# A change to a kernel

A Trainium2 kernel in raw Bass. Each change is traced through the code before it is run; then its result is given, and at the end why.

## The inputs

From the reference program:

~~~python
kernel_name = 'mk_early_fusion_d4_tok_img1024_r4_9e746f'
~~~

The reference program's inputs, by name, type and shape:

~~~text
x: float32 [16, 3, 96, 96]
txt: float32 [16, 77, 256]
L0_tok_W1: float32 [768, 256]
L0_tok_b1: float32 [256]
L0_tok_W2: float32 [256, 256]
L0_tok_b2: float32 [256]
L0_attn_W_dt: float32 [256, 256]
L0_attn_b_dt: float32 [256]
L0_attn_W_B: float32 [16, 256]
L0_attn_W_C: float32 [16, 256]
L0_attn_D_param: float32 [256]
L0_attn_A_log: float32 [256, 16]
L0_attn_gamma: float32 [256]
L0_attn_beta: float32 [256]
L0_ffn_gate_w: float32 [15, 256]
L0_ffn_fc1_w: float32 [15, 512, 256]
L0_ffn_fc1_b: float32 [15, 512]
L0_ffn_geglu_mult: float32 [15, 256]
L0_ffn_fc2_w: float32 [15, 256, 256]
L0_ffn_fc2_b: float32 [15, 256]
L0_ffn_s_fc1_w: float32 [1024, 256]
L0_ffn_s_fc1_b: float32 [1024]
L0_ffn_s_geglu_mult: float32 [512]
L0_ffn_s_fc2_w: float32 [256, 512]
L0_ffn_s_fc2_b: float32 [256]
L1_attn_W_f: float32 [768, 256]
L1_attn_b_f: float32 [768]
L1_attn_W_down: float32 [256, 384]
L1_ffn_W_fc: float32 [1024, 256]
L1_ffn_ln_w: float32 [1024]
L1_ffn_ln_b: float32 [1024]
L1_ffn_W_proj: float32 [256, 1024]
L2_attn_W_theta: float32 [64, 256]
L2_attn_W_phi: float32 [64, 256]
L2_attn_W_g: float32 [256, 256]
L2_ffn_w_gate: float32 [1024, 256]
L2_ffn_w_up: float32 [1024, 256]
L2_ffn_w_down: float32 [256, 1024]
L3_attn_params: float32 [16, 136]
L3_attn_Wv: float32 [256, 256]
L3_attn_bv: float32 [256]
L3_attn_Wo: float32 [256, 256]
L3_attn_bo: float32 [256]
L3_ffn_w_router: float32 [256, 8]
L3_ffn_w1: float32 [8, 256, 1024]
L3_ffn_b1: float32 [8, 1024]
L3_ffn_w2: float32 [8, 1024, 256]
L3_ffn_b2: float32 [8, 256]
~~~

## The kernel

This version passes the check below. Parts that the changes do not touch are left out, as marked.

~~~python
import numpy as np
import concourse.bass as bass
from concourse import mybir
from contextlib import ExitStack
F32 = mybir.dt.float32
F16 = mybir.dt.float16
I32 = mybir.dt.int32
U32 = mybir.dt.uint32
ALU = mybir.AluOpType
ACT = mybir.ActivationFunctionType
AX = mybir.AxisListType
NB = 16
L = 113
LP = 36
D = 256
KC = D // 128
GB = 4
NG = NB // GB
GT = GB * L
T = NB * L
WS = 64.0
ROWS = ((0, 112), (112, 1))
EPS = 1e-5
def wait_alone(eng, core, sem, value):
    if not isinstance(value, int):
        value = eng.to_reg(value)
    eng.wait_ge(core.gate, 1)
    eng.wait_ge(sem, value)
# ... lines 29 to 31 left out
    def step(self, ins):
        ins.then_inc(self.sem, 1)
        self.n += 1
        self.eng.wait_ge(self.sem, self.base + self.n)
# ... lines 36 to 41 left out
    def sb(self, name, shape, dt=F32):
        return self.ctx.enter_context(self.nc.sbuf_tensor(f"{self.name}_{name}", shape, dt))
# ... lines 44 to 59 left out
def split_weights(st, core, loads, again=()):
# ... lines 61 to 84 left out
    def sb(self, name, shape, dt=F32):
        return self.ctx.enter_context(self.nc.sbuf_tensor(name, shape, dt, side="right"))
# ... lines 87 to 97 left out
    def high(self, act, n):
        act.wait_ge(self.landed[n], 16)
        act.activation(self.loads[n][2], self.buf[n][:], ACT.Copy, scale=WS).then_inc(self.hi_done, 1)
    def low(self, dve, n):
        dve.wait_ge(self.hi_done, n + 1)
        dve.scalar_tensor_tensor(self.loads[n][3], self.buf[n][:], WS, self.loads[n][2], ALU.mult, ALU.subtract)
# ... lines 104 to 129 left out
        dram, out, scale = self.mats[i]
# ... lines 131 to 151 left out
class SharedWeights:
    FC = 4
    def __init__(self, early):
        FC = self.FC
        self.s1_hi, self.s1_lo = (early.sb(f"shared_{n}", [128, KC, 2 * FC * 128], F16) for n in ("s1_hi", "s1_lo"))
        self.s2_hi, self.s2_lo = (early.sb(f"shared_{n}", [128, FC, D], F16) for n in ("s2_hi", "s2_lo"))
        self.b1 = early.sb("shared_b1", [128, 2 * FC])
        self.b2_hi, self.b2_lo = early.sb("shared_b2_hi", [1, D], F16), early.sb("shared_b2_lo", [1, D], F16)
class GruWeights:
    EC = 3
    def __init__(self, early):
        EC = self.EC
# ... lines 164 to 166 left out
class GeluWeights:
    FC, HF = 8, 1024
# ... lines 169 to 177 left out
class GluWeights:
    FC, HF = 8, 1024
# ... lines 180 to 329 left out
def mm3(pe, out, w_hi, w_lo, x_hi, x_lo, start, stop):
    pe.matmul(out, w_hi, x_hi, start=start, stop=False)
    pe.matmul(out, w_hi, x_lo, start=False, stop=False)
    return pe.matmul(out, w_lo, x_hi, start=False, stop=stop)
# ... lines 334 to 349 left out
def stage_tokens(nc, core, d, m):
    PC = 6
# ... lines 352 to 355 left out
        w1_hi, w1_lo = st.sb("w1_hi", [128, PC, D], F16), st.sb("w1_lo", [128, PC, D], F16)
        w2_hi, w2_lo = st.sb("w2_hi", [128, KC, D], F16), st.sb("w2_lo", [128, KC, D], F16)
        b2_hi, b2_lo = st.sb("b2_hi", [1, D], F16), st.sb("b2_lo", [1, D], F16)
        b1 = st.sb("b1", [128, KC])
# ... lines 360 to 413 left out
                def step(at):
                    copy_tokens(at)
                    mw.low(dve, at)
# ... lines 417 to 472 left out
def stage_features(nc, core, name, src, affine=None, full=None, rows=None):
    with Stage(nc, name) as st:
# ... lines 475 to 484 left out
        with nc.Block() as block:
# ... lines 486 to 522 left out
            def _(act):
                for i in range(NG // 2):
                    for u in range(2):
                        for c in range(KC):
                            cols = bass.ds(i * (2 * GT) + u * GT, GT)
                            act.wait_ge(tp_ready, i * 4 + (u * KC + c + 1))
                            if affine is not None:
                                act.activation(core.xt_hi[:, c, cols], tp[u][c][:, 0:GT], ACT.Identity,
                                               bias=affine[1][:, c:c + 1],
                                               scale=affine[0][:, c:c + 1]).then_inc(hi_done, 1)
# ... lines 533 to 603 left out
def need(eng, sem, value):
    if not isinstance(value, int) or value > 0:
        eng.wait_ge(sem, value)
NS = 16
def stage_ssm_inputs(nc, core, d, ssm):
    with Stage(nc, "ssmin") as st:
# ... lines 610 to 613 left out
        row, low = st.sb("row", [128, 1], I32), st.sb("low", [128, 1])
# ... lines 615 to 627 left out
        with nc.Block() as block:
# ... lines 629 to 655 left out
            def _(act):
# ... lines 657 to 663 left out
                for i in range(NG):
                    for c in range(KC):
                        act.wait_ge(pd_ready, i * 2 + (c + 1))
                        act.activation(az[c][:], pd[c][:, 0:GT], ACT.Abs, bias=b_dt[:, c:c + 1],
                                       scale=1.0 / WS).then_inc(pd_abs, 1)
# ... lines 669 to 707 left out
def stage_ssm_scan(nc, core, ssm):
    R = 4
    UN = KC * NS
    with Stage(nc, "scan") as st:
# ... lines 712 to 714 left out
        pb, py = ([st.ps(f"{n}{j}", [128, 512]) for j in range(2)] for n in ("pb", "py"))
# ... lines 716 to 723 left out
        with nc.Block() as block:
# ... lines 725 to 744 left out
            def _(pe):
# ... lines 746 to 762 left out
                def turn(q, c):
                    pe.wait_ge(y_out, q * KC + (c + 1))
                    need(pe, added, q * KC + c)
                    for j in range(GB):
                        last = pe.transpose(pt[0:L, j, :], yt[c][:, j * L:(j + 1) * L], core.ident[:])
                    last.then_inc(turned, 1)
# ... lines 769 to 784 left out
            def _(act):
                act.wait_ge(zeroed, KC)
                def copy_out(q):
                    for c in range(KC):
                        act.wait_ge(summed, q * UN + (UN - KC + c + 1))
                        need(act, turned, q * KC)
                        act.activation(yt[c][:], py[c][:, 0:GT], ACT.Copy).then_inc(y_out, 1)
                def body(q, behind):
                    cols = bass.ds(q * GT, GT)
                    for n in range(NS):
                        act.wait_ge(c_ready, q * NS + (n + 1))
                        need(act, weighed, q * UN + KC * (n - 1))
                        act.activation(ct[n % 2][:], pc[:, 0:GT], ACT.Copy).then_inc(c_copied, 1)
                        for c in range(KC):
                            u = n * KC + c
                            need(act, scanned, q * UN + (u + 1 - KC))
                            act.activation(abar[c][:, 0:GT].rearrange("p (b t) -> p b t", t=L)[:, :, 1:L],
                                           ssm.dt[:, c, cols].rearrange("p (b t) -> p b t", t=L)[:, :, 1:L],
                                           ACT.Exp, scale=ssm.a[:, c * NS + n:c * NS + n + 1]).then_inc(decay, 1)
# ... lines 804 to 808 left out
            def _(dve):
                for c in range(KC):
                    dve.memset(abar[c][:, 0:GT].rearrange("p (b t) -> p b t", t=L)[:, :, 0:1], 0.0).then_inc(zeroed, 1)
                def add_y(q, c):
                    dve.wait_ge(turned, q * KC + (c + 1))
# ... lines 814 to 838 left out
class At:
    def __init__(self, i, c, n=4):
        self.i, self.c, self.n, self.j = i, c, n, i * n + c
    def of(self, depth):
        return self.c % depth, self.i * (self.n // depth) + self.c // depth
    def __add__(self, k):
        return At(self.i, self.c + k, self.n)
def steps(eng, n, body):
    for c in range(n % 4):
        body(At(0, c))
    with eng.Fori(0, n // 4) as i:
        for c in range(4):
            body(At(i, n % 4 + c))
PACK = 6
class Moe:
    def __init__(self, name, experts, picks, in_chunks, hid_chunks, gelu, mult, norm):
        self.name, self.E, self.K, self.NF, self.FH = name, experts, picks, in_chunks, hid_chunks
        self.gelu, self.mult, self.norm = gelu, mult, norm
        self.blocks = (picks * T + 127 * experts) // 128
        self.blocks += 1 - self.blocks % 2
        self.words = -(-self.blocks // PACK)
        self.halves = 2 if KC * in_chunks * 128 > 1024 else 1
        self.steps = experts * self.halves
    def buffers(self, nc, ctx, weights):
        def sb(name, shape, dt, ctx=ctx):
            return ctx.enter_context(nc.sbuf_tensor(f"{self.name}_{name}", shape, dt))
        self.b1 = sb("b1", [128, self.E, self.NF], F32)
        self.router_hi, self.router_lo = (sb(n, [128, KC * self.E], F16) for n in ("router_hi", "router_lo"))
        self.b2_hi, self.b2_lo = (sb(n, [self.E, D], F16) for n in ("b2_hi", "b2_lo"))
# ... lines 868 to 877 stand in the diff
        self.n1 = KC * m.NF * 128
        self.buf = [st.sb(f"wbuf{p}", [128, (self.n1 + m.FH * D) // m.halves]) for p in range(depth)]
        self.landed, self.hi_done, self.lo_done = ([st.sem(f"w_{n}{p}") for p in range(depth)]
                                                   for n in ("landed", "hi", "lo"))
        self.small, self.ready = st.sem("small_landed"), st.sem("mult_ready")
        self.w1h, self.w1l, self.w2h, self.w2l = (w[:].rearrange("p e k n -> p e (k n)")
                                                  for w in (m.w1_hi, m.w1_lo, m.w2_hi, m.w2_lo))
        if m.mult:
            self.gain = st.sb("gain", [128, m.E, m.FH])
        self.router, self.b2 = st.sb("router", [128, KC * m.E]), st.sb("b2", [m.E, D])
    def parts(self, at, w1, w2):
        m, n1, buf = self.m, self.n1, self.buf[at.of(self.depth)[0]]
        if m.halves == 2:
            half, expert = at.of(2)
            return [((w1, w2)[half][:, bass.ds(expert, 1), :], buf[:], None)]
        e = bass.ds(at.j, 1)
        return [(w1[:, e, :], buf[:, 0:n1], None)] + [
            (w2[:, e, f * D:(f + 1) * D], buf[:, n1 + f * D:n1 + (f + 1) * D],
             self.gain[:, e, f:f + 1].rearrange("p a b -> p (a b)")) for f in range(m.FH)]
    def load_small(self, sp):
# ... lines 898 to 900 left out
        sp.dma_start(m.b1[:], d[m.name + "b1"]).then_inc(self.small, 16)
        sp.dma_start(self.router[:], d[m.name + "router"]).then_inc(self.small, 16)
        sp.dma_start(self.b2[:], d[m.name + "b2"]).then_inc(self.small, 16)
    def load(self, sp, at):
        b, uses = at.of(self.depth)
        sp.wait_ge(self.lo_done[b], uses)
        sp.dma_start(self.buf[b][:].rearrange("p (a n) -> p a n", a=1),
                     self.d[self.m.name + "w"][:, bass.ds(at.j, 1), :]).then_inc(self.landed[b], 16)
    def high(self, act, at):
        b, uses = at.of(self.depth)
        act.wait_ge(self.landed[b], uses * 16 + 16)
        for dst, src, g in self.parts(at, self.w1h, self.w2h):
            ins = act.activation(dst, src.rearrange("p (a n) -> p a n", a=1), ACT.Copy if g is None
                                 else ACT.Identity, scale=WS if g is None else g)
        ins.then_inc(self.hi_done[b], 1)
    def scale_small(self, dve):
# ... lines 917 to 922 left out
        else:
            dve.tensor_scalar(m.b1[:], m.b1[:], WS, None, ALU.mult).then_inc(self.ready, 2)
# ... lines 925 to 928 left out
        dve.scalar_tensor_tensor(m.b2_lo[:], self.b2[:], WS, m.b2_hi[:], ALU.mult,
                                 ALU.subtract).then_inc(self.ready, 1)
        dve.wait_ge(self.ready, 5)
    def low(self, dve, at):
        b, uses = at.of(self.depth)
        dve.wait_ge(self.hi_done[b], uses + 1)
        for (dst, src, g), (hi, _, _) in zip(self.parts(at, self.w1l, self.w2l),
                                             self.parts(at, self.w1h, self.w2h)):
            ins = dve.scalar_tensor_tensor(dst, src.rearrange("p (a n) -> p a n", a=1),
                                           WS if g is None else g, hi, ALU.mult, ALU.subtract)
        ins.then_inc(self.lo_done[b], 1)
def stage_route(nc, core, m, d):
    E, K, N = m.E, m.K, m.blocks
    with Stage(nc, m.name + "r") as st:
# ... lines 943 to 968 left out
        (log_ready, log_out, shifted, exped, masks, hot_ready, counts, blocks_hot, blocks_numbered, lanes_hot, ids_ready,
         comb_done, turned, comb_high, comb_split) = (st.sem(n) for n in (
# ... lines 971 to 980 left out
        with nc.Block() as block:
            @block.gpsimd
            def _(pool):
# ... lines 984 to 1000 left out
                for q in range(NG):
                    pool.wait_ge(blocks_hot, q + 1)
                    g = slice(q * GB, (q + 1) * GB)
                    pool.tensor_tensor(by_seq[:, g, :], by_seq[:, g, :], token[:, g].unsqueeze(2)
                                       .to_broadcast([L, GB, K * N]), ALU.mult).then_inc(blocks_numbered, 1)
            @block.tensor
            def _(pe):
# ... lines 1008 to 1020 left out
                for q in range(NG):
# ... lines 1022 to 1026 left out
                    last.then_inc(turned, 1)
# ... lines 1028 to 1044 left out
            def _(act):
                act.preload_act_table(ACT.Exp)
                act.wait_ge(log_ready, 1)
                act.activation(logit[:], plog[:], ACT.Copy, scale=1.0 / WS).then_inc(log_out, 1)
                act.wait_ge(shifted, 1)
                act.activation(prob[:], part[:], ACT.Exp).then_inc(exped, 1)
                for q in range(NG):
                    act.wait_ge(turned, q + 1)
                    act.activation(comb_hi[:, q * GT:(q + 1) * GT], pcomb[q % 2][:, 0:GT],
                                   ACT.Copy).then_inc(comb_high, 1)
            @block.vector
            def _(dve):
# ... lines 1057 to 1061 left out
                dve.tensor_tensor(part[:], logit[:], over_e(top[:]), ALU.subtract).then_inc(shifted, 1)
# ... lines 1063 to 1066 left out
                for b in range(NB):
                    ins = dve.max(vals[:, b, :], prob[:, b, :])
                ch.step(ins)
                for b in range(NB):
                    ins = dve.max_index(idx[:, b, :], vals[:, b, :], prob[:, b, :])
                ch.step(ins)
                ch.step(dve.tensor_copy(idxf[:], idx[:]))
                for k in range(K):
                    ins = dve.tensor_tensor(hot[k][:], iota_e[:].unsqueeze(1).to_broadcast([L, NB, E]),
# ... lines 1076 to 1096 left out
                def split_comb(q):
                    dve.wait_ge(comb_high, q + 1)
                    dve.tensor_tensor(comb_lo[:, q * GT:(q + 1) * GT], pcomb[q % 2][:, 0:GT],
                                      comb_hi[:, q * GT:(q + 1) * GT], ALU.subtract).then_inc(comb_split, 1)
# ... lines 1101 to 1131 left out
                for q in range(NG):
                    add_bias(q * 2)
                    hot_rows(dve, lane_hot, iota_p, lane, q).then_inc(lanes_hot, 1)
                    add_bias(q * 2 + 1)
                ch.step(dve.tensor_tensor(past[:], bend[0:1, :].unsqueeze(1).to_broadcast([1, N, E]),
                                          iota_n[0:1, :].unsqueeze(2).to_broadcast([1, N, E]), ALU.is_le))
                dve.wait_ge(places, 1 + PACK)
                numbers = owner[:].rearrange("p w c -> p (w c)")[:, 0:N]
                ch.step(dve.tensor_reduce(out=numbers, in_=past[:], op=ALU.add, axis=AX.X))
                ch.step(dve.tensor_scalar(owner[:], owner[:], E - 1.0, None, ALU.min))
                dve.tensor_copy(m.expert[:], numbers)
                ch.step(dve.tensor_tensor(place[:], place[:], owner[:], ALU.mult))
                ch.step(dve.tensor_reduce(out=word[:], in_=place[:], op=ALU.add, axis=AX.X))
                ch.step(dve.tensor_copy(m.packed[:], word[:]))
                dve.wait_ge(ids_ready, 1)
                ch.step(dve.tensor_copy(m.ids[:], pids[:]))
# ... lines 1148 to 1161 stand in the diff
        py = [st.ps(f"py{p}", [128, 512]) for p in two]
        idx_ready, gathered, turned = ([st.sem(f"{n}{p}") for p in four] for n in ("idx_ready", "gathered", "turned"))
        xb_ready, h_ready, b1_ready, gate_ready, a_ready, hi_ready, lo_ready, y_ready, y_out, stored = (
# ... lines 1165 to 1170 stand in the diff
            @block.gpsimd
            def _(pool):
                if prepare is not None:
                    prepare.on_pool(pool)
                def gather(at):
                    p, before = at.of(4)
                    wait_alone(pool, core, turned[p], before)
                    pool.tensor_copy(idx[p][:], m.ids[:, bass.ds(at.j, 1)]).then_inc(idx_ready[p], 1)
                    wait_alone(pool, core, idx_ready[p], before + 1)
                    pool.indirect_dma_start(xg[p][:], None, m.rows[:, :],
                                            bass.IndirectOffsetOnAxis(ap=idx[p][:, 0:1], axis=0)
                                            ).then_inc(gathered[p], 16)
# ... lines 1183 to 1189 stand in the diff
                    bias(at)
                for n in range(3):
                    gather(At(0, n))
                steps(pool, N - 3, step)
                for n in range(N - 3, N):
                    bias(At(0, n))
            @block.tensor
            def _(pe):
                words = nc.values_load_multi_w_load_instructions(
                    m.packed[0:1, 0:m.words], engines=[mybir.EngineType.PE], min_val=0, max_val=16 ** PACK - 1)[1]
                def expert(n):
# ... lines 1201 to 1323 stand in the diff
                    p, before = at.of(2)
                    sp.wait_ge(y_out[p], before + 1)
                    sp.dma_start(m.out[bass.ds(at.j * 128, 128), :], yo[p][:]).then_inc(stored[p], 16)
                if prepare is not None:
                    prepare.on_sync(sp)
                steps(sp, N, store)
                if prepare is not None:
                    prepare.at_end(sp)
                sp.wait_ge(stored[0], 16 * ((N + 1) // 2))
                sp.wait_ge(stored[1], 16 * (N // 2))
class Combine:
    def __init__(self, st, m):
        self.m = m
        self.got = [[st.sb(f"got{j}{k}", [128, D]) for k in range(m.K)] for j in range(GB)]
        self.gathered = [st.sem(f"gathered{j}") for j in range(GB)]
        self.added, self.picks_added = st.sem("added"), st.sem("picks_added")
    def gather(self, pool, core):
        m = self.m
        for b in range(NB):
# ... lines 1343 to 1345 left out
            for k in range(m.K):
                pool.indirect_dma_start(self.got[j][k][:], None, m.out[:, :],
                                        bass.IndirectOffsetOnAxis(ap=m.slot[:, b, k:k + 1], axis=0)
                                        ).then_inc(self.gathered[j], 16)
    def add(self, dve, core, q, j):
        m = self.m
        dve.wait_ge(self.gathered[j], (q + 1) * (16 * m.K))
        b = bass.ds(q * GB + j, 1)
        for k in range(m.K):
            ins = dve.scalar_tensor_tensor(core.h[:, b, :], self.got[j][k][0:L, :].unsqueeze(1),
                                           m.weight[:, b, k:k + 1].rearrange("p a b -> p (a b)"), core.h[:, b, :],
                                           ALU.mult, ALU.add)
            if k < m.K - 1:
                ins.then_inc(self.picks_added, 1)
                dve.wait_ge(self.picks_added, (q * GB + j) * (m.K - 1) + (k + 1))
        ins.then_inc(self.added, 1)
def stage_combine(nc, core, m, out):
    with Stage(nc, m.name + "c") as st:
        combine = Combine(st, m)
        stored = st.sem("stored")
        rows = out.rearrange("b t d -> t b d")
        with nc.Block() as block:
            @block.sync
            def _(sp):
                for q in range(NG):
                    sp.wait_ge(combine.added, (q + 1) * GB)
                    for r, n in ROWS:
                        sp.dma_start(rows[r:r + n, q * GB:(q + 1) * GB, :],
                                     core.h[r:r + n, q * GB:(q + 1) * GB, :]).then_inc(stored, 16)
                sp.wait_ge(stored, 16 * len(ROWS) * NG)
# ... lines 1376 to 1382 left out
def stage_shared(nc, core, d, m, w, middle):
    FC = w.FC
    with Stage(nc, "shared") as st:
        s1_hi, s1_lo, s2_hi, s2_lo, b1, b2_hi, b2_lo = w.s1_hi, w.s1_lo, w.s2_hi, w.s2_lo, w.b1, w.b2_hi, w.b2_lo
        middle = middle(st)
        two, R = range(2), 3
        gate, a32 = ([st.sb(f"{n}{r}", [128, GT]) for r in range(R)] for n in ("gate", "a32"))
        a_hi, a_lo = ([st.sb(f"{n}{p}", [128, FC, GT], F16) for p in two] for n in ("a_hi", "a_lo"))
# ... lines 1391 to 1393 left out
        x_ready, g_ready, gated, a_ready, hi_ready, lo_ready = (st.sem(n) for n in (
# ... lines 1395 to 1397 left out
        with nc.Block() as block:
# ... lines 1399 to 1405 left out
            def _(pe):
                def features(q):
                    cols = slice(q * GT, (q + 1) * GT)
                    for f in range(FC):
                        n = q * FC + f
                        if n >= R:
                            pe.wait_ge(a_ready, n - R + 1)
# ... lines 1413 to 1418 left out
                def outputs(q):
                    pe.wait_ge(lo_ready, q * FC + FC)
# ... lines 1421 to 1437 left out
            def _(act):
                def high(q, f):
                    n = q * FC + f
                    act.wait_ge(a_ready, n + 1)
                    if f == 0 and q >= 2:
                        act.wait_ge(o_ready[0], (q - 1) * 2)
                        act.wait_ge(o_ready[1], (q - 1) * 2)
                    act.activation(a_hi[q % 2][:, f, :], a32[n % R][:], ACT.Copy).then_inc(hi_ready, 1)
                for q in range(NG):
                    for f in range(FC):
# ... lines 1448 to 1451 left out
                        act.activation(gate[n % R][:], pg[n % R][:, 0:GT], ACT.Gelu, bias=b1[:, FC + f:FC + f + 1],
                                       scale=1.0 / WS).then_inc(gated, 1)
# ... lines 1454 to 1458 left out
            def _(dve):
                def low(q, f):
                    n = q * FC + f
                    dve.wait_ge(hi_ready, n + 1)
                    dve.tensor_tensor(a_lo[q % 2][:, f, :], a32[n % R][:], a_hi[q % 2][:, f, :],
                                      ALU.subtract).then_inc(lo_ready, 1)
                    combine.add(dve, core, q, f)
# ... lines 1466 to 1488 left out
def stage_gru(nc, core, d, w, late):
    EC = w.EC
    LS = L + 1
    with Stage(nc, "gru") as st:
        wf_hi, wf_lo, wd_hi, wd_lo, bf, nbf = w.wf_hi, w.wf_lo, w.wd_hi, w.wd_lo, w.bf, w.nbf
        late = late(st)
        two = range(2)
# ... lines 1496 to 1501 left out
        k_ready, x_ready, sig_ready, sum_ready, drive_ready, scanned, hi_ready, lo_ready = (
# ... lines 1503 to 1505 left out
        N = NG * EC
        unit = lambda n: divmod(n, EC)
        groups = lambda t: t.rearrange("p (b t) -> p b t", t=L)
        with nc.Block() as block:
# ... lines 1510 to 1545 left out
            def _(act):
                act.wait_ge(edges, 4)
                def gates(n):
# ... lines 1549 to 1551 left out
                    act.activation(keep[p][:, :, 1:LS], groups(pk[p][:, 0:GT]), ACT.Sigmoid, bias=nbf[:, e:e + 1],
                                   scale=-1.0 / WS)
                    act.activation(zg[p][:], pk[p][:, 0:GT], ACT.Sigmoid, bias=bf[:, e:e + 1], scale=1.0 / WS)
                    act.wait_ge(x_ready, n + 1)
                    act.activation(sx[p][:], px[p][:, 0:GT], ACT.Sigmoid, bias=bf[:, EC + e:EC + e + 1],
                                   scale=1.0 / WS)
                    act.activation(rx[p][:], px[p][:, 0:GT], ACT.Relu, bias=bf[:, EC + e:EC + e + 1],
                                   scale=1.0 / WS).then_inc(sig_ready, 1)
# ... lines 1560 to 1613 left out
def stage_bit_gelu(nc, core, d, w):
    FC, HF = 8, 1024
    wq, wp, lnw, lnb = w.wq, w.wp, w.lnw, w.lnb
    with Stage(nc, "bgm") as st:
        two = range(2)
# ... lines 1619 to 1623 left out
        a_hi, a_lo = ([st.sb(f"{n}{p}", [128, FC, GT], F16) for p in two] for n in ("a_hi", "a_lo"))
        ph = [st.ps(f"ph{p}", [L, HF]) for p in two]
# ... lines 1626 to 1628 left out
        h_ready, gelu_done, stats, aggr, normed = (st.sem(n) for n in (
            "h_ready", "gelu_done", "stats", "aggr", "normed"))
        eps_added = st.sem("eps_added")
        t_ready, hi_ready, full_ready, lo_ready = (st.sem(n) for n in (
# ... lines 1633 to 1645 left out
        with nc.Block() as block:
# ... lines 1647 to 1654 left out
            def _(pe):
                def hidden(q, u, j):
                    p = j % 2
                    need(pe, gelu_done, q * GB + (j - 1))
                    tok = bass.ds(q * GT + j * L, L)
                    for s in range(2):
                        n = 0
                        for k in range(KC):
                            for x in (core.xt_hi, core.xt_lo):
                                last = pe.matmul(ph[p][:, s * 512:(s + 1) * 512], x[:, k, tok],
                                                 wq[:, k, s * 512:(s + 1) * 512], start=n == 0, stop=n == 3)
                                n += 1
                    last.then_inc(h_ready, 1)
# ... lines 1668 to 1688 left out
                def hidden(q, u, j):
                    p = j % 2
                    act.wait_ge(h_ready, q * GB + (j + 1))
                    need(act, normed, q * GB + (j - 1))
                    act.activation(g[p][:], ph[p][:], ACT.Gelu).then_inc(gelu_done, 1)
# ... lines 1694 to 1706 left out
                def hidden(q, u, j):
                    p, n = j % 2, q * GB + j
                    if j == 0:
                        need(dve, t_ready, q * FC - FC)
                    dve.wait_ge(gelu_done, n + 1)
                    need(dve, pow_ready, n)
                    dve.bn_stats(six[:, 0, :], g[p][:, 0:512])
                    dve.bn_stats(six[:, 1, :], g[p][:, 512:1024]).then_inc(stats, 1)
                    wait_alone(dve, core, stats, n + 1)
                    dve.bn_aggr(mv[:], six[:].rearrange("p a n -> p (a n)")).then_inc(aggr, 1)
                    dve.wait_ge(aggr, n + 1)
                    dve.tensor_scalar(mv[:, 1:2], mv[:, 1:2], EPS, None, ALU.add).then_inc(eps_added, 1)
# ... lines 1719 to 1750 left out
        two = range(2)
# ... lines 1752 to 1838 left out
def stage_bit_glu(nc, core, d, w):
    FC, HF = 8, 1024
# ... lines 1841 to 1912 left out
                    def turn(at):
                        p, uses = at.of(2)
                        pe.wait_ge(quant, at.j + 1)
                        need(pe, copied[p], uses)
                        for f in range(FC):
                            last = pe.transpose(pt[p][:, f, 0:L], qi[p][:, f * 128:(f + 1) * 128],
                                                core.ident16[0:L, 0:L])
                        last.then_inc(t_ready[p], 1)
# ... lines 1921 to 1938 left out
                    def step(at):
                        halves(at.j + 1)
                        turn(at)
                        down(at + -1)
# ... lines 1943 to 1978 left out
                    def step(at, behind):
                        (p, before), j = at.of(2), at.j
                        for s_ in range(2):
                            dve.wait_ge(silu_done, j * 2 + (s_ + 1))
                            dve.scalar_tensor_tensor(gu[p][:, s_ * 512:(s_ + 1) * 512], pu[s_][:],
                                                     deq[:, bass.ds(j, 1), 1:2].rearrange("p a n -> p (a n)"),
                                                     s[s_][:], ALU.mult, ALU.mult).then_inc(gu_done, 1)
                        if behind:
                            add(at + -2)
                        dve.wait_ge(gu_done, j * 2 + 2)
                        ch = Chain(dve, chain_sem, j * 5)
                        ch.step(dve.tensor_reduce(out=amax[p][:], in_=gu[p][:], op=ALU.max, axis=AX.X,
                                                  apply_absolute_value=True))
                        ch.step(dve.tensor_scalar(amax[p][:], amax[p][:], 1e-5, None, ALU.max))
                        need(dve, o_free[p], before)
                        dve.tensor_scalar(dq[p][:], amax[p][:], scales[0:L, 2:3], 1.0 / 127.0, ALU.mult, ALU.mult)
                        ch.step(dve.reciprocal(sc[p][:], amax[p][:]))
                        ch.step(dve.tensor_scalar(sc[p][:], sc[p][:], 127.0, None, ALU.mult))
                        ch.step(dve.tensor_scalar(gu[p][:], gu[p][:], sc[p][:], MAGIC, ALU.mult, ALU.add))
                        need(dve, t_ready[p], before)
                        dve.tensor_scalar(qi[p][:], gu[p][:], MAGIC, 127.0, ALU.subtract, ALU.min).then_inc(quant, 1)
# ... lines 2000 to 2019 left out
        two = range(2)
# ... lines 2021 to 2155 left out
                def turn(at, now, ahead1, ahead2, behind):
                    j, p = at.j, at.c % 2
                    if now:
                        second_pass(j, p, 0)
                    if ahead1:
                        first_pass(j + 1, 1 - p, 0)
                    if now:
                        second_pass(j, p, 2)
                    if now:
                        weigh_v(j, p, 0)
                        weigh_v(j, p, 1)
                    if behind:
                        project_out(j - 1)
                    if ahead1:
                        first_pass(j + 1, 1 - p, 2)
                    if ahead2:
                        project_u(j + 2)
                    if ahead1:
                        project_v(j + 1)
                    if ahead1:
                        turn_peaks(j + 1)
                    if now:
                        weigh_v(j, p, 2)
                        weigh_v(j, p, 3)
# ... lines 2180 to 2211 left out
                def turn(at, now, ahead1, ahead2, behind):
                    j, p = at.j, at.c % 2
                    if now:
                        exponential(j, 0)
                        exponential(j, 1)
                        round_prob(j, 0)
                        round_prob(j, 1)
                        if isinstance(j, int) and j == 0:
                            act.wait_ge(ones_set, 4)
                        take_v(j)
                    if behind:
                        take_o(j - 1)
                    if now:
                        exponential(j, 2)
                        exponential(j, 3)
                        round_prob(j, 2)
                        round_prob(j, 3)
                        if isinstance(j, int) and j == 0:
                            act.wait_ge(mw.ready, 2)
                        mw.high(act, at)
                    if ahead2:
                        take_q(j + 2)
                    if ahead1:
                        take_qm(j + 1)
# ... lines 2236 to 2288 left out
                def turn(at, now, ahead1, ahead2, behind):
                    j, p = at.j, at.c % 2
                    if behind:
                        normalize(j - 1)
                    if now:
                        split_v(j)
                    if ahead1:
                        maxima(j + 1, 1 - p, 0)
                        maxima(j + 1, 1 - p, 1)
                    if behind:
                        split_o(j - 1)
                    if behind:
                        add(j - 1)
                    if ahead1:
                        maxima(j + 1, 1 - p, 2)
                        maxima(j + 1, 1 - p, 3)
                        repeat_peaks(j + 1, 1 - p)
                    if ahead2:
                        split_u(j + 2, p)
                    if ahead1:
                        split_peaks(j + 1, 1 - p)
                    if now:
                        mw.low(dve, at)
# ... lines 2312 to 2315 left out
        sb = lambda n, s, dt=F32: ctx.enter_context(nc.sbuf_tensor(f"ssm_{n}", s, dt))
# ... lines 2317 to 2330 left out
        core = Core()
        def sb(name, shape, dt=F32):
            return ctx.enter_context(nc.sbuf_tensor(name, shape, dt))
        core.h = sb("h", [L, NB, D])
        core.xt_hi, core.xt_lo = sb("xt_hi", [128, KC, T], F16), sb("xt_lo", [128, KC, T], F16)
        core.ident, core.ident16 = sb("ident", [128, 128]), sb("ident16", [128, 128], F16)
        core.ones16, core.eps = sb("ones16", [128, 128], F16), sb("eps", [128, 1])
        core.mean, core.rstd = sb("mean", [L, NB]), sb("rstd", [L, NB])
        core.gate = nc.alloc_semaphore("gate", Stage.available.pop(0))
# ... lines 2340 to 2389 left out
def kmajor(w):
    K, N = w.shape
# ... lines 2392 to 2465 left out
~~~

## The check

Each version is built for the chip and then run in the instruction-level simulator with its race detector on. The run must end, and the outputs must be finite and agree with the reference within bounds. A version can fail by a data race, a semaphore race, a deadlock, NaN or inf, wrong values, a read of memory that it has not written, or a refusal by the build. The simulator fills memory that was never written with NaN and refuses most reads of bytes that still belong to an earlier tile.

## Change 1, to the kernel above

~~~diff
--- before.py
+++ after.py
@@ -868,10 +868,24 @@
         self.weight, self.slot = sb("weight", [L, NB, self.K], F32), sb("slot", [128, NB, self.K], U32)
         self.ids, self.expert = sb("ids", [128, self.blocks], U32), sb("expert", [1, self.blocks], I32)
         self.packed = sb("packed", [1, self.words], I32)
-        self.w1_hi, self.w1_lo = (sb(n, [128, self.E, KC, self.NF * 128], F16, weights) for n in ("w1_hi", "w1_lo"))
-        self.w2_hi, self.w2_lo = (sb(n, [128, self.E, self.FH, D], F16, weights) for n in ("w2_hi", "w2_lo"))
+        per1, per2 = KC * self.NF * 128, self.FH * D
+        (self.w1_hi, at1_hi), (self.w1_lo, at1_lo) = (
+            (sb(n, [128, self.E, KC, self.NF * 128], F16, weights), nc.sbuf_base - 2 * self.E * per1)
+            for n in ("w1_hi", "w1_lo"))
+        (self.w2_hi, at2_hi), (self.w2_lo, at2_lo) = (
+            (sb(n, [128, self.E, self.FH, D], F16, weights), nc.sbuf_base - 2 * self.E * per2)
+            for n in ("w2_hi", "w2_lo"))
+        def pieces(name, at, per, width):
+            return [nc.alloc_sbuf_tensor_at(f"{self.name}_{name}_{i}", [128, self.E * per - i * width], F16,
+                                            offset=at + 2 * i * width) for i in range(per // width)]
+        self.pieces1 = [pieces(n, at, per1, 128) for n, at in (("w1h", at1_hi), ("w1l", at1_lo))]
+        self.pieces2 = [pieces(n, at, per2, D) for n, at in (("w2h", at2_hi), ("w2l", at2_lo))]
         self.rows = nc.dram_tensor(f"{self.name}_rows", [T, D], F32, kind="Internal").ap()
         self.out = nc.dram_tensor(f"{self.name}_out", [self.blocks * 128, D], F32, kind="Internal").ap()
+    def first(self, e, k, f):
+        return [w[k * self.NF + f][:, bass.ds(e * (KC * self.NF * 128), 128)] for w in self.pieces1]
+    def second(self, e, f):
+        return [w[f][:, bass.ds(e * (self.FH * D), D)] for w in self.pieces2]
 class MoeWeights:
     def __init__(self, st, m, d, depth):
         self.m, self.d, self.depth = m, d, depth
@@ -1148,14 +1162,14 @@
 def stage_experts(nc, core, m, prepare=None):
     N, NF, FH = m.blocks, m.NF, m.FH
     with Stage(nc, m.name + "x") as st:
-        two, four = range(2), range(4)
+        two, three, four = range(2), range(3), range(4)
         idx = [st.sb(f"idx{p}", [128, 1], U32) for p in four]
         xg = [st.sb(f"xg{p}", [128, D]) for p in four]
         xb = [st.sb(f"xb{p}", [128, 2 * KC, 128], F16) for p in two]
         b1 = [st.sb(f"b1{p}", [128, 1, NF]) for p in two]
         gate = [st.sb(f"gate{p}", [128, FH, 128]) for p in two] if m.gelu else None
         act32 = [st.sb(f"a{p}", [128, FH, 128]) for p in two]
-        a_hi, a_lo = ([st.sb(f"{n}{p}", [128, FH, 128], F16) for p in two] for n in ("ah", "al"))
+        a_hi, a_lo = ([st.sb(f"{n}{r}", [128, FH, 128], F16) for r in three] for n in ("ah", "al"))
         yo = [st.sb(f"yo{p}", [128, D]) for p in two]
         pt = [st.ps(f"pt{p}", [128, 1024], F16) for p in two]
         ph = [st.ps(f"ph{p}", [128, NF, 128]) for p in two]
@@ -1165,6 +1179,7 @@
             [st.sem(f"{n}{p}") for p in two] for n in (
                 "xb_ready", "h_ready", "b1_ready", "gate_ready", "a_ready", "hi_ready", "lo_ready", "y_ready",
                 "y_out", "stored"))
+        taken = a_ready if m.gelu else lo_ready
         if prepare is not None:
             prepare = prepare(st)
         with nc.Block() as block:
@@ -1183,7 +1198,7 @@
                 def bias(at):
                     p, before = at.of(2)
                     e = pool.value_load(m.expert[0:1, bass.ds(at.j, 1)], min_val=0, max_val=m.E - 1)
-                    wait_alone(pool, core, lo_ready[p], before)
+                    wait_alone(pool, core, taken[p], before)
                     pool.tensor_copy(b1[p][:], m.b1[:, bass.ds(e, 1), :]).then_inc(b1_ready[p], 1)
                 def step(at):
                     gather(at + 3)
@@ -1201,123 +1216,141 @@
                     e = (words[n // PACK] >> (4 * (n % PACK))) & 15
                     return nc.s_assert_within(e, 0, m.E - 1, skip_runtime_bounds_check_because=
                                               "the router's stage bounds each number by the last expert")
-                def turn(at):
-                    (p, before), (q, uses) = at.of(2), at.of(4)
-                    pe.wait_ge(gathered[q], uses * 16 + 16)
-                    need(pe, xb_ready[p], before)
+                def turn(n):
+                    p, q = n % 2, n % 4
+                    pe.wait_ge(gathered[q], n // 4 * 16 + 16)
+                    need(pe, xb_ready[p], n // 2)
                     for c in range(2 * KC):
                         last = pe.transpose(pt[p][:, c * 128:(c + 1) * 128],
                                             xg[q][:].bitcast(F16)[:, c * 128:(c + 1) * 128], core.ident16[:])
                     last.then_inc(turned[q], 1)
-                def first(at, e):
-                    p, before = at.of(2)
-                    pe.wait_ge(xb_ready[p], before + 1)
-                    need(pe, lo_ready[p], before)
+                def first(n, e):
+                    p = n % 2
+                    pe.wait_ge(xb_ready[p], n // 2 + 1)
+                    need(pe, taken[p], n // 2)
                     for f in range(NF):
                         for k in range(KC):
-                            w = [w[:, bass.ds(e, 1), k, f * 128:(f + 1) * 128].rearrange("p a n -> p (a n)")
-                                 for w in (m.w1_hi, m.w1_lo)]
-                            last = mm3(pe, ph[p][:, f, :], w[0], w[1], xb[p][:, k, :], xb[p][:, KC + k, :],
+                            last = mm3(pe, ph[p][:, f, :], *m.first(e, k, f), xb[p][:, k, :], xb[p][:, KC + k, :],
                                        k == 0, k == KC - 1)
                     last.then_inc(h_ready[p], 1)
-                def second(at, e):
-                    p, before = at.of(2)
-                    need(pe, y_out[p], before)
-                    pe.wait_ge(hi_ready[p], before + 1)
-                    pe.wait_ge(lo_ready[p], before + 1)
+                def second(n, e):
+                    p, r = n % 2, n % 3
+                    need(pe, y_out[p], n // 2)
+                    pe.wait_ge(hi_ready[p], n // 2 + 1)
+                    pe.wait_ge(lo_ready[p], n // 2 + 1)
                     for f in range(FH):
-                        w = [w[:, bass.ds(e, 1), f, :].rearrange("p a n -> p (a n)") for w in (m.w2_hi, m.w2_lo)]
-                        last = mm3(pe, py[p][:, 0:D], a_hi[p][:, f, :], a_lo[p][:, f, :], w[0], w[1],
+                        last = mm3(pe, py[p][:, 0:D], a_hi[r][:, f, :], a_lo[r][:, f, :], *m.second(e, f),
                                    f == 0, f == FH - 1)
                     last.then_inc(y_ready[p], 1)
-                turn(At(0, 0))
-                turn(At(0, 1))
-                ahead = expert(0)
-                first(At(0, 0), ahead)
+                e = [None] * N
+                turn(0)
+                turn(1)
+                e[0] = expert(0)
+                first(0, e[0])
+                turn(2)
+                e[1] = expert(1)
+                first(1, e[1])
                 for n in range(N):
-                    e = ahead
+                    if n + 3 < N:
+                        turn(n + 3)
                     if n + 2 < N:
-                        turn(At(0, n + 2))
-                    if n + 1 < N:
-                        ahead = expert(n + 1)
-                        first(At(0, n + 1), ahead)
-                    second(At(0, n), e)
+                        e[n + 2] = expert(n + 2)
+                        first(n + 2, e[n + 2])
+                    second(n, e[n])
                     if prepare is not None:
                         prepare.on_tensor(pe, n)
             @block.scalar
             def _(act):
-                def take_tokens(at):
-                    (p, before), (q, uses) = at.of(2), at.of(4)
-                    act.wait_ge(turned[q], uses + 1)
-                    need(act, h_ready[p], before)
+                def take_tokens(n):
+                    p = n % 2
+                    act.wait_ge(turned[n % 4], n // 4 + 1)
+                    need(act, h_ready[p], n // 2)
                     act.activation(xb[p][:].rearrange("p c n -> p (c n)"), pt[p][:, 0:2 * KC * 128],
                                    ACT.Copy).then_inc(xb_ready[p], 1)
-                def hidden(at):
-                    p, before = at.of(2)
-                    act.wait_ge(h_ready[p], before + 1)
-                    act.wait_ge(b1_ready[p], before + 1)
+                def take_gate(n):
+                    p = n % 2
+                    act.wait_ge(h_ready[p], n // 2 + 1)
+                    act.wait_ge(b1_ready[p], n // 2 + 1)
+                    need(act, a_ready[p], n // 2)
+                    for f in range(FH):
+                        ins = act.activation(gate[p][:, f, :], ph[p][:, FH + f, :], ACT.Gelu,
+                                             bias=b1[p][:, 0, FH + f:FH + f + 1], scale=1.0 / WS)
+                    ins.then_inc(gate_ready[p], 1)
+                def high(n):
+                    p, r = n % 2, n % 3
+                    if n >= 3:
+                        act.wait_ge(y_ready[(n - 3) % 2], (n - 3) // 2 + 1)
                     if m.gelu:
-                        need(act, a_ready[p], before)
-                        for f in range(FH):
-                            ins = act.activation(gate[p][:, f, :], ph[p][:, FH + f, :], ACT.Gelu,
-                                                 bias=b1[p][:, 0, FH + f:FH + f + 1], scale=1.0 / WS)
-                        ins.then_inc(gate_ready[p], 1)
-                        act.wait_ge(a_ready[p], before + 1)
-                        need(act, y_ready[p], before)
-                        act.activation(a_hi[p][:], act32[p][:], ACT.Copy).then_inc(hi_ready[p], 1)
-                    else:
-                        need(act, y_ready[p], before)
-                        for f in range(FH):
-                            ins = act.activation(a_hi[p][:, f, :], ph[p][:, f, :], ACT.Relu,
-                                                 bias=b1[p][:, 0, f:f + 1])
-                        ins.then_inc(hi_ready[p], 1)
-                def step(at):
-                    take_tokens(at + 2)
-                    hidden(at + 1)
-                take_tokens(At(0, 0))
-                take_tokens(At(0, 1))
-                hidden(At(0, 0))
-                for n in range(N - 2):
-                    step(At(0, n))
+                        act.wait_ge(a_ready[p], n // 2 + 1)
+                        act.activation(a_hi[r][:], act32[p][:], ACT.Copy).then_inc(hi_ready[p], 1)
+                        return
+                    act.wait_ge(h_ready[p], n // 2 + 1)
+                    act.wait_ge(b1_ready[p], n // 2 + 1)
+                    for f in range(FH):
+                        ins = act.activation(a_hi[r][:, f, :], ph[p][:, f, :], ACT.Relu, bias=b1[p][:, 0, f:f + 1])
+                    ins.then_inc(hi_ready[p], 1)
+                take_tokens(0)
+                take_tokens(1)
+                if m.gelu:
+                    take_gate(0)
+                    take_tokens(2)
+                    high(0)
+                    take_gate(1)
+                else:
+                    high(0)
+                    take_tokens(2)
+                    high(1)
+                for n in range(N):
+                    if m.gelu and n + 1 < N:
+                        high(n + 1)
+                    if n + 3 < N:
+                        take_tokens(n + 3)
+                    if n + 2 < N:
+                        take_gate(n + 2) if m.gelu else high(n + 2)
                     if prepare is not None:
                         prepare.on_scalar(act, n)
-                hidden(At(0, N - 1))
             @block.vector
             def _(dve):
-                def hidden(at):
-                    p, before = at.of(2)
+                def product(n):
+                    p = n % 2
                     if m.gelu:
-                        dve.wait_ge(gate_ready[p], before + 1)
-                        need(dve, hi_ready[p], before)
-                        for f in range(FH):
+                        dve.wait_ge(gate_ready[p], n // 2 + 1)
+                    else:
+                        dve.wait_ge(h_ready[p], n // 2 + 1)
+                        dve.wait_ge(b1_ready[p], n // 2 + 1)
+                    need(dve, hi_ready[p], n // 2)
+                    for f in range(FH):
+                        if m.gelu:
                             ins = dve.scalar_tensor_tensor(act32[p][:, f, :], ph[p][:, f, :], b1[p][:, 0, f:f + 1],
                                                            gate[p][:, f, :], ALU.add, ALU.mult)
-                        ins.then_inc(a_ready[p], 1)
-                    else:
-                        dve.wait_ge(hi_ready[p], before + 1)
-                        for f in range(FH):
+                        else:
                             ins = dve.tensor_scalar(act32[p][:, f, :], ph[p][:, f, :], b1[p][:, 0, f:f + 1], 0.0,
                                                     ALU.add, ALU.max)
-                        ins.then_inc(a_ready[p], 1)
-                        dve.wait_ge(a_ready[p], before + 1)
-                    dve.wait_ge(hi_ready[p], before + 1)
-                    need(dve, y_ready[p], before)
-                    dve.tensor_tensor(a_lo[p][:], act32[p][:], a_hi[p][:], ALU.subtract).then_inc(lo_ready[p], 1)
-                def output(at):
-                    p, before = at.of(2)
-                    dve.wait_ge(y_ready[p], before + 1)
-                    need(dve, stored[p], before * 16)
+                    ins.then_inc(a_ready[p], 1)
+                def low(n):
+                    p, r = n % 2, n % 3
+                    dve.wait_ge(a_ready[p], n // 2 + 1)
+                    dve.wait_ge(hi_ready[p], n // 2 + 1)
+                    if n >= 3:
+                        dve.wait_ge(y_ready[(n - 3) % 2], (n - 3) // 2 + 1)
+                    dve.tensor_tensor(a_lo[r][:], act32[p][:], a_hi[r][:], ALU.subtract).then_inc(lo_ready[p], 1)
+                def output(n):
+                    p = n % 2
+                    dve.wait_ge(y_ready[p], n // 2 + 1)
+                    need(dve, stored[p], n // 2 * 16)
                     dve.tensor_scalar(yo[p][:], py[p][:, 0:D], 1.0 / (WS * WS), None,
                                       ALU.mult).then_inc(y_out[p], 1)
-                def step(at):
-                    hidden(at + 1)
-                    output(at)
-                hidden(At(0, 0))
-                for n in range(N - 1):
-                    step(At(0, n))
-                    if prepare is not None:
+                for n in range(-2, N):
+                    if m.gelu and 0 <= n + 1 < N:
+                        low(n + 1)
+                    if n + 2 < N:
+                        product(n + 2)
+                        if not m.gelu:
+                            low(n + 2)
+                    if n >= 0:
+                        output(n)
+                    if prepare is not None and n >= 0:
                         prepare.on_vector(dve, n)
-                output(At(0, N - 1))
             @block.sync
             def _(sp):
                 def store(at):
~~~

### Trace

1. The hunks.
- Hunk 1 (`Moe.buffers`): keeps the four weight tensors, records an address for each from `nc.sbuf_base`, and lays aliases `pieces1`, `pieces2` over them with `alloc_sbuf_tensor_at`. Adds `Moe.first` and `Moe.second`.
- Hunk 2: `a_hi`, `a_lo` go from two slots to three, indexed by `r = n % 3`.
- Hunk 3: new name `taken`, `a_ready` with gelu and `lo_ready` without.
- Hunk 4: Pool's `bias` waits on `taken[p]` before it rewrites `b1[p]`.
- Hunk 5, PE: `turn` runs three ahead, `first` two ahead and waits on `taken`, and weights come from the aliases.
- Hunk 5, ACT: `hidden` splits into `take_gate` and `high`, with a new prologue and loop.
- Hunk 5, DVE: `hidden` splits into `product` and `low`, looped from `n = -2`. In the relu branch, `dve.wait_ge(hi_ready[p], before + 1)` ahead of the `ph` read gives way to waits on `h_ready` and `b1_ready`.

2. Alias indices. Piece `i` starts `2 * i * width` bytes past `at`. `first` takes piece `k*NF + f` at element `e*per1`, which is element `e*per1 + k*NF*128 + f*128` of `w1`, the old slice. The end for the last expert is `(E-1)*per1 + 128`, and the shortest piece has `E*per1 - (per1 - 128)` elements, the same number. `second` works out alike with `D`. The address `nc.sbuf_base - 2*E*per` is right only if `sbuf_base` points just past the newest tensor. That builder code is left out. The bytes are written by `MoeWeights.high` and `low` under `w1_hi` and its siblings, not under the alias names; how the simulator treats such a read is not printed either.

3. Gelu branch, ACT counts. The prologue runs `take_gate(0)`, `take_tokens(2)`, `high(0)`, `take_gate(1)`. The loop at `n = 0` runs `high(1)`, `take_tokens(3)`, `take_gate(2)`. `high` thus runs once for each of 0 to N-1, and `take_gate` likewise. DVE runs `product(0)`, `low(0)`, `product(1)`, `low(1)`, `product(2)`, `output(0)`. The last trips give `low(N-1)` at `n = N-2` and `output(N-1)` at `n = N-1`.

4. Gelu branch: can the queues cycle? PE order is `turn(0)`, `turn(1)`, `first(0)`, `turn(2)`, `first(1)`, `turn(3)`, `first(2)`, `second(0)`.
- `turn(2)` needs `xb_ready[0] >= 1`, from `take_tokens(0)`.
- `take_tokens(2)` needs `turned[2] >= 1` and `h_ready[0] >= 1`, both earlier on PE.
- `turn(3)` needs gather 3. Pool's `step` at 0 issues `gather(3)` with `turned[3] >= 0` before `bias(0)`.
- `first(2)` needs `a_ready[0] >= 1` from `product(0)`, which needs `take_gate(0)`.
- `high(3)` needs `y_ready[0] >= 1` from `second(0)`, which needs only `high(0)` and `low(0)`.
- `bias(2)` waits for `a_ready[0] >= 1`, after `gather(5)`, which needs `turned[1] >= 1`.
Each wait points to earlier work, so no cycle forms here.

5. Gelu branch, buffers. ACT reads `ph[p]` in `take_gate`, and DVE reads it only after `gate_ready[p]`, which rides on ACT's last read. `first(n+2)` and `bias(n+2)` wait on `a_ready[p]`, after both readers. `a_hi[r]` and `a_lo[r]` are rewritten after `y_ready[(n-3)%2] >= (n-3)//2 + 1`: for `n = 4` that is `y_ready[1] >= 1`, which is `second(1)`, the last reader of slot 1. `product(2)` rewrites `act32[0]` after `hi_ready[0] >= 1`, which covers ACT's read. DVE's own `low(0)` read sits two ops back in the same queue with no wait on `lo_ready` ahead of the rewrite; this is a same-engine write after read, as the old code also issued it, and it ranks low.

6. Relu branch, counts. ACT runs `high(0)`, `take_tokens(2)`, `high(1)`, then per trip `take_tokens(n+3)`, `high(n+2)`. DVE runs `product(0)`, `low(0)`, `product(1)`, `low(1)`, `product(2)`, `low(2)`, `output(0)`. `first(2)` needs `lo_ready[0] >= 1` from `low(0)`, which needs `high(0)`. `low(3)` needs `second(0)`, which needs `hi_ready[0]` and `lo_ready[0]` at 1. Every increment awaited is produced earlier in its queue.

7. Relu branch: who reads `ph[0]` for block 0, and in what order? ACT in `high(0)`:
`act.wait_ge(h_ready[p], n // 2 + 1)`, `act.wait_ge(b1_ready[p], n // 2 + 1)`, then `act.activation(a_hi[r][:, f, :], ph[p][:, f, :], ACT.Relu, ...)`.
DVE in `product(0)`:
`dve.wait_ge(h_ready[p], n // 2 + 1)`, `dve.wait_ge(b1_ready[p], n // 2 + 1)`, `need(dve, hi_ready[p], n // 2)`, then `dve.tensor_scalar(act32[p][:, f, :], ph[p][:, f, :], ...)`.
With `n = 0` the `need` value is 0, and `need` emits nothing for an integer 0. Both engines are released by the same two events, `h_ready[0] = 1` and `b1_ready[0] = 1`. At `n = 2` the wait is `hi_ready[0] >= 1`, which is `high(0)`, not `high(2)`. At the last block it is again the block two before. On DVE the wait on `hi_ready[p] >= n//2 + 1` appears only in `low`, after the PSUM reads. The removed line `dve.wait_ge(hi_ready[p], before + 1)` was the one that put DVE's read behind ACT's.

8. Do two reads matter? `ph[p]` comes from `st.ps`, shape `[128, NF, 128]` in PSUM. Both engines read the same columns `f*128` to `f*128 + 127` over all 128 partitions, so the same bank and the same quadrants. The Trainium skill, in PSUM — Partial Sum Buffer, states that any two engines on one bank and quadrant at once raise a collision, a ScalarE read against a VectorE read included, and that colliding readers mostly get wrong data. No semaphore orders `high(n)` against `product(n)`, so the pair is an unordered bank conflict on every block of a relu stage.

9. Is the relu branch built? The lines that construct the `Moe` objects are left out. The printed lines carry a relu path on ACT and DVE, a `halves == 2` path without gain, and the `else` of `scale_small`, and the diff gives that branch its own prologue and `taken`. These point to a second mixture without gelu.

10. Remaining places. `take_tokens(n)` reads `pt[p]` after `turned` and before `turn(n+2)`, which waits on `xb_ready[p]`. `output(n)` reads `py[p]` after `y_ready`, and `second(n+2)` waits on `y_out`. PSUM shapes are unchanged. SBUF grows by one slot each of `a_hi` and `a_lo`. `expert(n+2)` keeps three values live on PE rather than two. The `prepare` hooks now run for N trips; their bodies are left out.

11. Weighing. The counts and queue orders close in steps 3 to 6. The alias address and alias reads of step 2 rest on unprinted builder behaviour and cannot carry the verdict, though a refusal or an unwritten read there would come first. The fault shown by printed lines is step 7: ACT's `Relu` read and DVE's `tensor_scalar` read of `ph[p][:, f, :]` are unordered from block 0 of a relu expert stage. The forecast is a PSUM bank conflict reported as a data race.

Verdict before the run: it fails with a data race (chance of passing: 20 in 100).

### Result

The version read memory that it had not written, or went out of bounds.

~~~text
RuntimeError: Attempt to read data for sbuf tensor m0_w1h_0_77 (id: 29) accessed memory that's potentially conflicting with
  - m0_w1_hi (line 864, 
~~~

## Trying a fix

The message, cut after "line 864,", says a read of sbuf tensor m0_w1h_0_77 (id: 29) potentially conflicts with m0_w1_hi; 864 belongs to m0_w1_hi, in `buffers`. `pieces` lays piece 0 of `w1h` at `at1_hi`, over live `w1_hi`. `MoeWeights.high` writes that memory as `w1_hi`; PE's `first` reads it as the alias, without owning it. Moving offsets cannot cure two names for live bytes, so `Moe.first` and `Moe.second` must slice the owning tensors. The `w1l`, `w2h` and `w2l` pieces have the same slip. The address is unchanged: `e*per1 + k*NF*128 + f*128`. Separately, step 7's missing ordering must be supplied: relu `product(n)` needs `hi_ready[p] >= n//2 + 1` before reading `ph[p]`, because `high(n)` reads the same PSUM bytes.

~~~diff
--- before.py
+++ after.py
@@ -869,22 +869,13 @@
         self.ids, self.expert = sb("ids", [128, self.blocks], U32), sb("expert", [1, self.blocks], I32)
         self.packed = sb("packed", [1, self.words], I32)
-        per1, per2 = KC * self.NF * 128, self.FH * D
-        (self.w1_hi, at1_hi), (self.w1_lo, at1_lo) = (
-            (sb(n, [128, self.E, KC, self.NF * 128], F16, weights), nc.sbuf_base - 2 * self.E * per1)
-            for n in ("w1_hi", "w1_lo"))
-        (self.w2_hi, at2_hi), (self.w2_lo, at2_lo) = (
-            (sb(n, [128, self.E, self.FH, D], F16, weights), nc.sbuf_base - 2 * self.E * per2)
-            for n in ("w2_hi", "w2_lo"))
-        def pieces(name, at, per, width):
-            return [nc.alloc_sbuf_tensor_at(f"{self.name}_{name}_{i}", [128, self.E * per - i * width], F16,
-                                            offset=at + 2 * i * width) for i in range(per // width)]
-        self.pieces1 = [pieces(n, at, per1, 128) for n, at in (("w1h", at1_hi), ("w1l", at1_lo))]
-        self.pieces2 = [pieces(n, at, per2, D) for n, at in (("w2h", at2_hi), ("w2l", at2_lo))]
+        self.w1_hi, self.w1_lo = (sb(n, [128, self.E, KC, self.NF * 128], F16, weights) for n in ("w1_hi", "w1_lo"))
+        self.w2_hi, self.w2_lo = (sb(n, [128, self.E, self.FH, D], F16, weights) for n in ("w2_hi", "w2_lo"))
         self.rows = nc.dram_tensor(f"{self.name}_rows", [T, D], F32, kind="Internal").ap()
         self.out = nc.dram_tensor(f"{self.name}_out", [self.blocks * 128, D], F32, kind="Internal").ap()
     def first(self, e, k, f):
-        return [w[k * self.NF + f][:, bass.ds(e * (KC * self.NF * 128), 128)] for w in self.pieces1]
+        return [w[:, bass.ds(e, 1), k, f * 128:(f + 1) * 128].rearrange("p a n -> p (a n)")
+                for w in (self.w1_hi, self.w1_lo)]
     def second(self, e, f):
-        return [w[f][:, bass.ds(e * (self.FH * D), D)] for w in self.pieces2]
+        return [w[:, bass.ds(e, 1), f, :].rearrange("p a n -> p (a n)") for w in (self.w2_hi, self.w2_lo)]
 class MoeWeights:
     def __init__(self, st, m, d, depth):
@@ -1317,6 +1308,5 @@
                         dve.wait_ge(gate_ready[p], n // 2 + 1)
                     else:
-                        dve.wait_ge(h_ready[p], n // 2 + 1)
-                        dve.wait_ge(b1_ready[p], n // 2 + 1)
+                        dve.wait_ge(hi_ready[p], n // 2 + 1)
                     need(dve, hi_ready[p], n // 2)
                     for f in range(FH):
~~~

The owning tensors now serve both writes and reads, with slices the passing kernel used. The relu wait orders ACT's `ph` read before DVE's and closes no cycle: `high(n)` waits at most for `second(n-3)`, whose `output(n-5)` is earlier on DVE. Left risks are the PE registers with expert numbers taken two blocks ahead, the extra `a_hi` and `a_lo` slots, and the unprinted `prepare` hooks, now called for N trips. They leave moderate doubt. Chance of passing: 74 in 100.

The patched version passed the check.

The run confirms that reads through the owning tensors pass; the patched version was not run on a chip. The patch removes the reported fault by giving up the aliases. If the aliases addressed the bytes of the owning tensors, PE reads the same bytes as before, and this half of the patch only quiets the check. The relu wait does change the program: it gives up the overlap of `product` with `high`. The relu wait was not tested alone. The forecast's "waits at most for `second(n-3)`" is false: `high(n)` also waits for `first(n)`, later on PE, which needs `low(n-2)`, earlier on DVE.

## Why change 1 failed

The rule comes from the check and the message: the simulator refuses most reads of bytes that belong to another tensor. The original kernel wrote and read the weights under one name, and relu's `hidden` held `dve.wait_ge(hi_ready[p], before + 1)` ahead of the `ph` read. Likely only the checker objects to the alias: if `nc.sbuf_base - 2 * self.E * per1` is the tensor's start, the alias addresses the written bytes.

The trace in hindsight. Step 2 reached the place: the bytes are written "under `w1_hi` and its siblings, not under the alias names". It then said "how the simulator treats such a read is not printed either". That is false, because the check states that the simulator refuses most reads of bytes that still belong to an earlier tile.

Step 11 granted that a refusal there "would come first", yet set the point aside as unable to "carry the verdict" and forecast a data race. The printed waits rank it first: `high(0)` and relu `product(0)` both wait on `h_ready[0]`, which `first(0)` raises only after its alias reads.

Steps 7 and 8 agree with the code and with the Trainium skill's PSUM — Partial Sum Buffer, but no run shows that conflict. One count in step 5 is off: `low(0)` is not "two ops back" from `product(2)`, since `product(1)` (FH instructions) and `low(1)` lie between them. Step 5 is also wrong that the old code issued this write after read with no wait on `lo_ready`: there `first` held `need(pe, lo_ready[p], before)`, so `lo_ready`, `h_ready` and `gate_ready` ordered the rewrite of `act32[p]` behind that read. The patched version keeps the change's wait on `taken`, so with gelu `lo_ready` no longer orders the rewrite; `a_ready` from `product(1)`, which `high(1)` awaits ahead of `take_gate(2)`, and then `gate_ready` order the rewrite of `act32[0]` in `product(2)` behind the read in `low(0)`.

To carry over. When a change lays a second SBUF tensor over an existing one with `alloc_sbuf_tensor_at` and reads through it, check under which name the bytes were written; if they were written only under the existing tensor's name, expect the simulator, which refuses most such reads, to refuse the first read through the new one. Rank that read ahead of any fault whose waits depend on it.
